# A change to a kernel

A Trainium2 kernel in raw Bass. Each change is traced through the code before it is run; then its result is given, and at the end why.

## The inputs

From the reference program:

~~~python
kernel_name = 'mk_flamingo_gated_d2_seqx_r8_eec3c5'
~~~

The reference program's inputs, by name, type and shape:

~~~text
x: float32 [64, 64, 256]
ctx_2048: float32 [64, 64, 256]
mask_BxSx4224_bf0: bool [64, 64, 528]
g_xattn: float32 [2]
g_ffn: float32 [2]
L0_xattn_wq: float32 [256, 256]
L0_xattn_wk: float32 [256, 256]
L0_xattn_wv: float32 [256, 256]
L0_xattn_wo: float32 [256, 256]
L0_ffn_w1: float32 [682, 256]
L0_ffn_w3: float32 [682, 256]
L0_ffn_w2: float32 [256, 682]
L1_xattn_w: float32 [256]
L1_xattn_u: float32 [256]
L1_ffn_router_w: float32 [256, 8]
L1_ffn_shared_gate: float32 [256, 256]
L1_ffn_shared_up: float32 [256, 256]
L1_ffn_shared_down: float32 [256, 256]
L1_ffn_w_gate: float32 [8, 256, 128]
L1_ffn_w_up: float32 [8, 256, 128]
L1_ffn_w_down: float32 [8, 128, 256]
~~~

## The kernel

This version passes the check below. Parts that the changes do not touch are left out, as marked.

~~~python
from contextlib import ExitStack
import concourse.bass as bass
from concourse import mybir
ALU = mybir.AluOpType
ACT = mybir.ActivationFunctionType
AX = mybir.AxisListType
F32 = mybir.dt.float32
F32R = mybir.dt.float32r
P = 128
EPS = 1e-5
# ... lines 11 to 18 stand in the diff
          ("A", "ctxT0"), ("A", "ctxT1"), ("W", "z2T0"), ("W", "z2T1")] + TRANSIT[TRANSIT.index(("A", "scores")):]
CHUNKS = [("M", c) for c in range(10)] + [("A", c) for c in range(6)]
SUMS = [("M", "y"), ("A", "y")]
LAG = {"A": 0, "W": 1, "M": 2}
class Turn:
    def __init__(self, i, blocks, fixed):
        self.i, self.fixed = i, fixed
        self.on = {s: not fixed or 0 <= i - lag < blocks for s, lag in LAG.items()}
        self.blocks = blocks
        self.second = fixed and i == 1
        self.closing = fixed and i == blocks
        self.last = fixed and i == blocks + 1
    def count(self, stage, per, k):
        if self.fixed:
            return (self.i - LAG[stage]) * per + k
        return self.i * per + (k - LAG[stage] * per)
    def shared(self, order, name, bank=None):
# ... lines 36 to 43 left out
        if self.fixed:
# ... lines 45 to 47 left out
    def before(self, order):
        if self.fixed:
            return sum(min(max(self.i - LAG[s], 0), self.blocks) for s, _ in order)
        return self.i * len(order) - sum(LAG[s] for s, _ in order)
def build(nc, x, ctx_in, g_xattn, g_ffn, wqT, wkT, wvT, woT, w1T, w3T, w2T, decay, bonus, router,
          s_gate, s_up, s_down, e_gate, e_up, e_down, out, comb_dram):
    B, S, D = x.shape
    HID = w1T.shape[1]
    E, _, F = e_gate.shape
    NT = 4
    TOK = NT * P
    NB = B * S // TOK
    NS = TOK // S
    KH = D // P
    HC = -(-HID // P)
    HR = HID - (HC - 1) * P
    HALF = P // 2
    assert HR <= HALF
    SC = s_gate.shape[1] // P
    MC = SC + E
    S1 = S + 1
    SCALE = float(D) ** -0.5
    assert (S, D, F, KH, HC, MC) == (64, 256, P, 2, 6, 10)
# ... lines 71 to 77 stand in the diff
        def sem(name):
            return stack.enter_context(nc.semaphore(name))
        transit = [stack.enter_context(nc.psum_tensor(f"transit{n}", [P, TOK], F32)) for n in range(2)]
        gate_ps = [stack.enter_context(nc.psum_tensor(f"gate_ps{n}", [P, TOK], F32)) for n in range(2)]
        up_ps = [stack.enter_context(nc.psum_tensor(f"up_ps{n}", [P, TOK], F32)) for n in range(2)]
        sums = [stack.enter_context(nc.psum_tensor(f"sums{n}", [P, TOK], F32)) for n in range(2)]
        qkv_h = sb("qkv_h", [P, 3, KH, D], F32R)
        qkv_l = sb("qkv_l", [P, 3, KH, D], F32R)
        wo = sb("wo", [P, KH, D])
        w13 = sb("w13", [P, 2, KH, HC * P], F32R)
        w2 = sb("w2", [P, HC, D], F32R)
# ... lines 89 to 92 left out
        down_h = sb("down_h", [P, MC, D], F32R)
        down_l = sb("down_l", [P, MC, D], F32R)
        RW = P // NT
        route_w = sb("route_w", [P, KH, RW])
        ident = sb("ident", [P, P])
# ... lines 98 to 101 left out
        before = sb("before", [P, E, E])
# ... lines 103 to 112 left out
        xa = sb("xa", [P, NT, D])
        ctx_tok = sb("ctx_tok", [P, NT * D])
        probs = ctx_tok[:, 0:TOK].rearrange("p (t k) -> p t k", t=NT)
        probsT = ctx_tok[:, TOK:2 * TOK]
        ctx_row = ctx_tok[:, :].rearrange("p (t d) -> p t d", t=NT)
        vals = sb("vals", [P, NT, 2, D])
        keys = sb("keys", [P, KH, NT, 4, S])
        zqo = sb("zqo", [P, NT * D])
        za_row = zqo[:, :].rearrange("p (t d) -> p t d", t=NT)
        qo = zqo[:, :].rearrange("p (h n) -> p h n", h=KH)
# ... lines 123 to 135 left out
        x2 = sb("x2", [P, NT, D])
# ... lines 137 to 141 left out
        grow = sb("grow", [2, D], F32R)
        pos_no = sb("pos_no", [2, S], mybir.dt.int32)
        minus_pos = sb("minus_pos", [2, S], F32R)
        grow_raw, grow_rest = x2[0:2, 0], x2[0:2, 1]
        wk = sb("wk", [P, KH * 7 * wide])
        wk_parts = wk[:, :].rearrange("p (h c n) -> p h c n", h=KH, c=7)
        zw_row = wk[:, 4 * wide:4 * wide + NT * D].rearrange("p (t d) -> p t d", t=NT)
# ... lines 149 to 156 left out
        def seqs(h, c, first):
            return flat(h, c).rearrange("p (b s) -> p b s", b=NS)[:, :, first:first + S]
        EK, EV, QS, PS = range(4)
        late = sb("late", [P, 3 * NT * D])
        x3, out_row = (late[:, n * NT * D:(n + 1) * NT * D].rearrange("p (t d) -> p t d", t=NT) for n in range(2))
        comb_sb = late[:, 2 * NT * D:].rearrange("p (a n) -> p a n", a=2)
        assert 2 * TOK == NT * D and MC * D <= 3 * NT * D
# ... lines 164 to 168 left out
        pinv = sb("pinv", [P, NT])
        beats, ties = (flat(1, c)[:, 0:NT * E * E].rearrange("p (r e f) -> p r e f", r=NT, e=E) for c in (5, 6))
        ranks = sb("ranks", [P, NT, E])
        combine = sb("combine", [P, E, NT])
        combT_sb = flat(0, 6)[0:NT * E, 0:P]
        logitsT = flat(1, 4)[:, 0:P]
        act_sb = sb("act_sb", [P, 2, TOK])
# ... lines 176 to 181 stand in the diff
        abs_set, abs_w2_set, abs_all, tern_chain, tern_set = (
# ... lines 183 to 189 stand in the diff
        bn_seen = sem("bn_seen")
        mv_done = {"A": sem("mv_done_a"), "W": sem("mv_done_w")}
        var_done = {"A": sem("var_done_a"), "W": sem("var_done_w")}
        rstd_done = {"A": sem("rstd_done_a"), "W": sem("rstd_done_w")}
        shift_done = {"A": sem("shift_done_a"), "W": sem("shift_done_w")}
        z_done = {"A": sem("z_done_a"), "W": sem("z_done_w")}
        za_h_set, zm_h_set, smax_set, nsmax_set, rinv_set, rgain_set, vw_set = (
            sem("za_h_set"), sem("zm_h_set"), sem("smax_set"), sem("nsmax_set"), sem("rinv_set"), sem("rgain_set"), sem("vw_set"))
        chan_chain, chan_exp, chan_set, grow_high, grow_set, pos_zero, pos_set = (
            sem("chan_chain"), sem("chan_exp"), sem("chan_set"), sem("grow_high"), sem("grow_set"), sem("pos_zero"), sem("pos_set"))
        q_done, p_done, ev_set, num_set, den_set, dinv_set, yw_set = (
            sem("q_done"), sem("p_done"), sem("ev_set"), sem("num_set"), sem("den_set"), sem("dinv_set"), sem("yw_set"))
        lmax_set, pexp_set, route_chain, combine_set, combT_out = (
            sem("lmax_set"), sem("pexp_set"), sem("route_chain"), sem("combine_set"), sem("combT_out"))
        rows_kept = sem("rows_kept")
        comb_in = [sem(f"comb_in{n}") for n in range(2)]
        up_full, tanh_done, gated_one, gated, weighted, hid_h_set, hid_l_set, down_done, sums_free = (
            sem("up_full"), sem("tanh_done"), sem("gated_one"), sem("gated"), sem("weighted"), sem("hid_h_set"),
            sem("hid_l_set"), sem("down_done"), sem("sums_free"))
        def bank_of(use):
            return TRANSIT.index(use) % 2
        def wait_full(eng, t, stage, name):
            n = bank_of((stage, name))
            eng.wait_ge(t_full[n], t.shared(TRANSIT, (stage, name), n))
            return transit[n]
        def wait_taken(eng, t, stage, *names, claims=None):
            last = {bank_of((stage, name)): name for name in names}
            for n, name in last.items():
                if claims is None or n != bank_of(claims):
                    eng.wait_ge(t_free[n], t.shared(TRANSIT, (stage, name), n))
        def free_of(stage, name):
            return t_free[bank_of((stage, name))]
# ... lines 222 to 227 left out
        def wait_back(eng, s, t, chunk, back):
            n = chunk_no(t, chunk) - back
            if not t.fixed or n > 0:
# ... lines 231 to 233 left out
        def recurrence_out(t):
            return (xa, za_h, za_l) if t.closing else (x2, zm_h, zm_l)
# ... lines 236 to 247 left out
        n_qkv, n13, n2, MW = 3 * KH * D, 2 * KH * HID, HC * D, MC * D
        raw_qkv = wk[:, 0:n_qkv]
        raw13 = wk[:, n_qkv:n_qkv + n13].rearrange("p (w k e) -> p w k e", w=2, k=KH)
        raw2 = wk[:, n_qkv + n13:n_qkv + n13 + n2].rearrange("p (c e) -> p c e", c=HC)
        raw_gate, raw_up = (wk[:, n_qkv + n * MW:n_qkv + (n + 1) * MW] for n in range(2))
        raw_down = late[:, 0:MW]
        assert MW <= n13 and n_qkv + 2 * MW <= KH * 7 * wide
        spare13 = wk[:, n_qkv + n13 + n2:n_qkv + n13 + n2 + KH * HID].rearrange("p (k e) -> p k e", k=KH)
        spare2 = wk[:, 0:n2].rearrange("p (c e) -> p c e", c=HC)
        assert n_qkv + n13 + n2 + KH * HID <= KH * 7 * wide and n2 <= n_qkv
        SPLITS = {name: n + 1 for n, name in enumerate(("wq", "wk", "wv", "down", "gate", "up"))}
        flat4 = "p k c f -> p (k c f)"
        parts = {
            "gate": (raw_gate, gate_h[:].rearrange(flat4), gate_l[:].rearrange(flat4)),
            "up": (raw_up, up_h[:].rearrange(flat4), up_l[:].rearrange(flat4)),
            "down": (raw_down, down_h[:].rearrange("p c e -> p (c e)"), down_l[:].rearrange("p c e -> p (c e)")),
        }
# ... lines 265 to 279 stand in the diff
                full = (HC - 1) * P
                sp.dma_start(raw2[:, 0:HC - 1], w2T[0:full].rearrange("(c p) e -> p c e", p=P)).then_inc(tern_in, 16)
                sp.wait_ge(pads_set, 2)
                sp.dma_start(raw2[0:HR, HC - 1], w2T[full:HID]).then_inc(tern_in, 16)
                sp.dma_start(decay_sb[:], decay.rearrange("(h p) -> p h", p=P), allow_slow_non_contiguous=True).then_inc(consts_in, 16)
                sp.dma_start(bonus_sb[:], bonus.rearrange("(h p) -> p h", p=P), allow_slow_non_contiguous=True).then_inc(consts_in, 16)
# ... lines 286 to 292 stand in the diff
                sp.dma_start(down[:, SC:MC], e_down.rearrange("e f d -> f e d")).then_inc(down_in, 16)
                sp.wait_ge(abs_w2_set, 1)
                sp.dma_start(raw2[HALF:HALF + HR, HC - 1], w2T[full:HID]).then_inc(tail_in, 16)
                for n, (raw, shared, expert, s) in enumerate(((raw_gate, s_gate, e_gate, gate_in), (raw_up, s_up, e_up, up_in))):
                    sp.wait_ge(tern_set, n + 2)
                    four = raw.rearrange("p (k c f) -> p k c f", k=KH, c=MC)
                    for k in range(KH):
                        sp.dma_start(four[:, k, 0:SC], shared[k * P:(k + 1) * P].rearrange("p (c f) -> p c f", f=P)).then_inc(s, 16)
                        sp.dma_start(four[:, k, SC:MC], expert[:, k * P:(k + 1) * P].rearrange("e p f -> p e f")).then_inc(s, 16)
            def turn(t):
                first = t.fixed and t.i == 0
                if first:
                    sp.dma_start(xa[:], x_rows[0]).then_inc(x_in, 16)
                    attention_weights()
                if t.second:
                    sp.wait_ge(low_set, SPLITS["down"])
                    sp.dma_start(attention_rows(t), x_rows[t.i]).then_inc(x_in, 16)
                if t.on["A"]:
# ... lines 311 to 318 stand in the diff
                if first:
                    other_weights()
                if t.on["M"]:
                    wait_taken(sp, t, "M", "combT")
                    if not t.fixed or t.count("M", 1, 0) > 0:
                        for half in comb_in:
                            sp.wait_ge(half, t.count("M", 8 * E, 0))
                    sp.dma_start(comb_dram.rearrange("e (r n) -> (e r) n", r=NT), combT_sb).then_inc(combT_out, 16)
                    sp.wait_ge(combT_out, t.count("M", 16, 16))
                    for c in range(SC, MC):
                        n = scaled_chunk(t, c)
                        if not t.fixed or n > 2:
# ... lines 331 to 333 left out
                    sp.dma_start(out_rows[t.i - LAG["M"]], out_row[:]).then_inc(out_done, 16)
            turns(sp, turn, turn, turn, turn)
            sp.wait_ge(out_done, 16 * NB)
            sp.wait_ge(combT_out, 16 * NB)
        @block.tensor
        def _(pe):
            pe.wait_ge(consts_set, 2)
            def keep_clock(count):
                for _ in range(count):
                    nc.tensor.matmul(up_ps[1][:, 0:P], ones[:], ones[:], start=True, stop=True)
            def weights_split(name):
                pe.wait_ge(low_set, SPLITS[name])
            def abs_sums():
                pe.wait_ge(abs_set, 4)
                pe.wait_ge(abs_w2_set, 1)
                nc.tensor.matmul(gate_ps[0][:, 0:3], ones[:], abs_sum[:], start=True, stop=True).then_inc(abs_all, 1)
            def claim(t, stage, name):
                n = bank_of((stage, name))
                before_me = t.shared(TRANSIT, (stage, name), n) - 1
                if not t.fixed or before_me > 0:
                    pe.wait_ge(t_free[n], before_me)
                return transit[n], t_full[n]
            def turn_rows(t, stage, name, source, h):
                bank, full = claim(t, stage, name)
                for r in range(NT):
                    last = nc.tensor.transpose(bank[:, r * P:(r + 1) * P], source[:, r, h * P:(h + 1) * P], ident[:])
                last.then_inc(full, 1)
            def split_product(o, lhs, rhs, first, final, group=True):
                (lh, ll), (rh, rl) = lhs, rhs
                pairs = [(lh, rh)] + ([(lh, rl)] if rl is not None else []) + ([(ll, rh)] if ll is not None else [])
                for n, (a, b) in enumerate(pairs):
                    last = nc.tensor.matmul(o, a, b, start=first and n == 0, stop=final and n == len(pairs) - 1,
                                            skip_group_check=not group)
                return last
            def context_T(t):
                pe.wait_ge(ctx_row_in, t.count("A", 16, 16))
# ... lines 370 to 375 left out
            def keys_T(t):
                pe.wait_ge(z_done["W"], t.count("W", 2, 1))
                if t.fixed and t.i == LAG["W"]:
                    pe.wait_ge(grow_set, 1)
                    pe.wait_ge(pos_set, 1)
                for h in range(KH):
                    bank, full = claim(t, "W", f"z2T{h}")
                    for r in range(NT):
                        nc.tensor.matmul(bank[:, r * P:(r + 1) * P], zw_row[:, r, h * P:(h + 1) * P], ident[:], start=r == 0, stop=False,
                                         is_transpose=True, skip_group_check=True)
                    nc.tensor.matmul(bank[:], grow[:, h * P:(h + 1) * P], minus_pos[:].unsqueeze(1).broadcast_to([2, NS, S]),
                                     start=False, stop=True, skip_group_check=True).then_inc(full, 1)
            def q_and_k(t):
                wait_taken(pe, t, "A", "z0T0", "z0T1", claims=("A", "q0"))
                for w, name in enumerate("qk"):
                    if t.fixed and t.i == 0:
                        weights_split(f"w{name}")
                    for m in range(KH):
                        bank, full = claim(t, "A", f"{name}{m}")
                        cols = slice(m * P, (m + 1) * P)
                        for k in range(KH):
                            last = split_product(bank[:], (qkv_h[:, w, k, cols], qkv_l[:, w, k, cols]),
                                                 (za_h[:, k], za_l[:, k]), k == 0, k == KH - 1)
                        last.then_inc(full, 1)
            def values(t):
                if t.fixed and t.i == 0:
                    weights_split("wv")
                for pair in range(2):
                    bank, full = claim(t, "A", f"v{pair}")
                    for r in range(2):
                        rows_ = slice((2 * pair + r) * P, (2 * pair + r + 1) * P)
                        for k in range(KH):
# ... lines 408 to 413 stand in the diff
                for r in range(NT):
                    for q in range(2):
                        for h in range(KH):
                            last = nc.tensor.matmul(
                                bank[q * S:(q + 1) * S, r * P:(r + 1) * P], qo[:, h, (2 * r + q) * S:(2 * r + q + 1) * S],
                                keys[:, h, r, 2 * q:2 * q + 2].rearrange("p c s -> p (c s)"), start=h == 0, stop=h == KH - 1)
                last.then_inc(full, 1)
            def probs_T(t):
                wait_taken(pe, t, "A", "scores", claims=("A", "pT"))
                bank, full = claim(t, "A", "pT")
                for r in range(NT):
# ... lines 425 to 450 stand in the diff
                for pair in range(2):
                    bank, full = claim(t, "W", f"yT{pair}")
                    for r in range(2):
                        for h in range(KH):
                            last = nc.tensor.transpose(bank[:, r * D + h * P:r * D + (h + 1) * P],
                                                       vw[:, h, (2 * pair + r) * P:(2 * pair + r + 1) * P], ident[:])
                    last.then_inc(full, 1)
            def route(t):
                wait_taken(pe, t, "W", "z3T0", "z3T1", claims=("W", "route"))
                if t.fixed and t.i == LAG["W"]:
                    pe.wait_ge(route_in, 16)
                bank, full = claim(t, "W", "route")
# ... lines 463 to 468 left out
                last.then_inc(full, 1)
            def logits_T(t):
                wait_taken(pe, t, "W", "route", claims=("W", "logits"))
                bank, full = claim(t, "W", "logits")
                nc.tensor.transpose(bank[:, 0:P], logitsT, ident[:]).then_inc(full, 1)
            def up(t, chunk):
# ... lines 475 to 477 left out
                if stage == "M":
                    _, z_h, z_l = experts_in(t)
                    for ps, wh, wl in ((gate_ps, gate_h, gate_l), (up_ps, up_h, up_l)):
# ... lines 481 to 483 left out
                else:
                    if c == 0:
                        wait_taken(pe, t, "A", "z1T0", "z1T1")
                        if t.fixed and t.i == 0:
                            pe.wait_ge(tern_set, 3)
                    cols = slice(c * P, (c + 1) * P)
                    for w, ps in enumerate((gate_ps,) if is_tail(chunk) else (gate_ps, up_ps)):
                        for k in range(KH):
                            last = split_product(ps[pos][:], (w13[:, w, k, cols], None), (za_h[:, k], za_l[:, k]),
                                                 k == 0, k == KH - 1)
                last.then_inc(up_full, 1)
            def combine_T(t):
                pe.wait_ge(combine_set, t.count("M", 1, 1))
                bank, full = claim(t, "M", "combT")
                nc.tensor.transpose(bank[0:NT * E, 0:P], combine[:].rearrange("p e r -> p (e r)"), ident[:]).then_inc(full, 1)
            def down(t, chunk):
# ... lines 500 to 504 left out
                if c == 0:
                    n = t.shared(SUMS, (stage, "y")) - 1
                    if not t.fixed or n > 0:
                        pe.wait_ge(sums_free, n)
                w = (down_h[:, c], down_l[:, c]) if stage == "M" else (w2[:, c], None)
                for r in range(NT):
                    rows_ = slice(r * P, (r + 1) * P)
                    hid = hid_h[:, pos, rows_], None if is_tail(chunk) else hid_l[:, pos, rows_]
                    last = split_product(sums[r // 2][:, (r % 2) * D:(r % 2 + 1) * D], hid, w, c == 0 and r % 2 == 0, final, group=False)
                last.then_inc(down_done, 1)
            def turn(t):
                first, t1 = t.fixed and t.i == 0, Turn(1, NB, True)
# ... lines 517 to 520 left out
                def m_down(*chunks):
                    for c in chunks if m else ():
                        down(t, ("M", c))
                def f_up(c):
                    up(t, ("A", c))
                    if c >= 2:
                        down(t, ("A", c - 2))
                if t.fixed and t.i == LAG["M"]:
                    weights_split("up")
# ... lines 530 to 535 stand in the diff
                    combine_T(t)
                m_up(2)
                m_down(0)
                if w:
                    keys_T(t)
# ... lines 541 to 547 stand in the diff
                if first:
                    keep_clock(6)
                q_and_k(t)
                values(t)
                m_down(3)
                scores(t)
# ... lines 554 to 570 stand in the diff
                m_down(6)
                if first:
                    keep_clock(30)
                z_T(t, "A", "z1T", za_row, 2)
                m_up(9)
                m_down(7)
                if first:
                    keep_clock(6)
                f_up(0)
                m_down(8)
# ... lines 581 to 583 left out
                m_down(9)
# ... lines 585 to 590 left out
                if first:
# ... lines 592 to 597 left out
                else:
                    keep_clock(3)
                down(t, ("A", HC - 1))
            def second(t):
                def f_up(c):
                    up(t, ("A", c))
                    if c >= 2:
                        down(t, ("A", c - 2))
                q_and_k(t)
                values(t)
                keep_clock(6)
# ... lines 609 to 620 stand in the diff
                f_up(0)
                f_up(1)
                f_up(2)
                y_T(t)
                for c in range(3, HC - 1):
                    f_up(c)
                z_T(t, "W", "z3T", zw_row, 2)
# ... lines 628 to 632 left out
            def closing(t):
# ... lines 634 to 636 left out
                def m_down(*chunks):
                    for c in chunks:
                        down(t, ("M", c))
# ... lines 640 to 642 left out
                m_down(0)
                keys_T(t)
                for c in range(3, MC - 1):
                    m_up(c)
                    m_down(c - 2)
                y_T(t)
                m_up(MC - 1)
                m_down(MC - 3)
                z_T(t, "W", "z3T", zw_row, 2)
                m_down(MC - 2)
                route(t)
                m_down(MC - 1)
# ... lines 655 to 666 left out
        def _(act):
            def high(name):
                act.wait_ge(*loaded[name])
                raw, high_part, _ = parts[name]
                nc.scalar.activation(high_part, raw, ACT.Copy).then_inc(high_set, 1)
# ... lines 672 to 677 left out
            def high_parts(t, stage, which, dst, done):
                for h in range(KH):
                    bank = wait_full(act, t, stage, f"{which}{h}")
                    nc.scalar.activation(dst[:, h], bank[:], ACT.Copy).then_inc(done, 1)
            def context_T(t):
                if not t.fixed or t.i > 0:
                    act.wait_ge(vw_set, t.count("A", 1, 0))
                for h in range(KH):
                    bank = wait_full(act, t, "A", f"ctxT{h}")
                    nc.scalar.activation(keys[:, h, :, 1:3].rearrange("p t c s -> p t (c s)"),
                                         bank[:].rearrange("p (t n) -> p t n", t=NT), ACT.Copy).then_inc(free_of("A", f"ctxT{h}"), 1)
            def keep_context(t):
                if t.on["W"]:
                    wait_full(act, t, "W", "yT1")
                for h in range(KH):
                    last = nc.scalar.activation(vw[:, h].rearrange("p (t n) -> p t n", t=NT),
                                                keys[:, h, :, 1:3].rearrange("p t c s -> p t (c s)"), ACT.Copy)
                last.then_inc(vw_set, 1)
            def keep_rows(t):
# ... lines 697 to 699 left out
                nc.scalar.activation(x3.rearrange("p t d -> p (t d)"), x2[:].rearrange("p t d -> p (t d)"), ACT.Copy).then_inc(rows_kept, 1)
            def queries(t):
                for m in range(KH):
                    bank = wait_full(act, t, "A", f"q{m}")
                    nc.scalar.activation(qo[:, m], bank[:], ACT.Copy).then_inc(free_of("A", f"q{m}"), 1)
            def own_keys(t):
                for m in range(KH):
                    bank = wait_full(act, t, "A", f"k{m}")
                    nc.scalar.activation(keys[:, m, :, 0:4:3], bank[:].rearrange("p (t q s) -> p t q s", t=NT, q=2),
                                         ACT.Copy).then_inc(free_of("A", f"k{m}"), 1)
            def values(t):
                for pair in range(2):
                    bank = wait_full(act, t, "A", f"v{pair}")
                    for q in range(2):
                        half = slice(q * S, (q + 1) * S)
                        last = nc.scalar.activation(vals[half, 2 * pair:2 * pair + 2, q],
                                                    bank[half].rearrange("p (r d) -> p r d", r=2), ACT.Copy)
                    last.then_inc(free_of("A", f"v{pair}"), 1)
            def softmax(t):
                bank = wait_full(act, t, "A", "scores")
                act.wait_ge(nsmax_set, t.count("A", 1, 1))
                for r in range(NT):
                    last = nc.scalar.activation(probs[:, r], bank[:, r * P:(r + 1) * P], ACT.Exp, bias=nsmax[:, r:r + 1],
                                                scale=SCALE, accum_out=psum_row[:, r:r + 1])
                last.then_inc(free_of("A", "scores"), 1)
# ... lines 725 to 734 stand in the diff
                for h in range(KH):
                    bank = wait_full(act, t, "W", f"z2T{h}")
                    if not t.fixed or t.count("W", 1, 0) > 0:
                        act.wait_ge(yw_set, t.count("W", KH, h + 1 - KH))
                    nc.scalar.activation(seqs(h, EK, 1), bank[:].rearrange("p (b s) -> p b s", b=NS), ACT.Exp).then_inc(free_of("W", f"z2T{h}"), 1)
            def keep_logits(t):
                bank = wait_full(act, t, "W", "route")
                nc.scalar.activation(logitsT, bank[:, 0:P], ACT.Copy).then_inc(free_of("W", "route"), 1)
# ... lines 743 to 745 left out
            def squash(t, chunk):
# ... lines 747 to 751 left out
                nc.scalar.activation(act_sb[0:n, pos], gate_ps[pos][0:n], ACT.Tanh,
                                     scale=0.5 if stage == "M" else half_s[0:n, 0:1]).then_inc(tanh_done, 1)
            def combine_T(t):
                bank = wait_full(act, t, "M", "combT")
                if not t.fixed or t.count("M", 1, 0) > 0:
                    act.wait_ge(combT_out, t.count("M", 16, 0))
                nc.scalar.activation(combT_sb, bank[0:NT * E, 0:P], ACT.Copy).then_inc(free_of("M", "combT"), 1)
            def high_hidden(t, chunk):
# ... lines 760 to 767 left out
                nc.scalar.activation(hid_h[0:n, pos], act_sb[0:n, pos], ACT.Copy).then_inc(hid_h_set, 1)
            def turn(t):
                first, t1 = t.fixed and t.i == 0, Turn(1, NB, True)
# ... lines 771 to 774 left out
                def m_chunk(c, high=True):
                    if m:
                        if c >= 1 and high:
                            high_hidden(t, ("M", c - 1))
                        squash(t, ("M", c))
                def f_chunk(c):
                    squash(t, ("A", c))
# ... lines 782 to 789 stand in the diff
                if m:
                    combine_T(t)
                if w:
                    normalise(t, "W", 1, x2, zw_row, rstd_w, shift_w)
                m_chunk(2)
# ... lines 795 to 800 stand in the diff
                queries(t)
                own_keys(t)
                values(t)
                if first:
                    act.wait_ge(tern_in, 64)
                    act.wait_ge(low_set, SPLITS["wv"])
                    nc.scalar.activation(spare2, raw2, ACT.Abs, accum_out=abs_sum[:, 2:3]).then_inc(abs_w2_set, 1)
                    act.wait_ge(consts_in, 80)
                    nc.scalar.activation(gains[:], gains[:], ACT.Tanh).then_inc(gains_set, 1)
                    act.wait_ge(chan_set, 1)
                    nc.scalar.activation(gamma[:], gamma[:], ACT.Exp).then_inc(chan_exp, 1)
                    nc.scalar.activation(fade[:], fade[:], ACT.Exp).then_inc(chan_exp, 1)
                    nc.scalar.activation(grow[:], grow_raw, ACT.Copy).then_inc(grow_high, 1)
# ... lines 814 to 821 stand in the diff
                m_chunk(7)
                normalise(t, "A", 2, xa, za_row, rstd_a, shift_a)
                m_chunk(8)
                high_parts(t, "A", "z1T", za_h, za_h_set)
                if first:
                    high("gate")
                m_chunk(9)
                if m:
                    high_hidden(t, ("M", MC - 1))
                if first:
# ... lines 832 to 834 left out
                if first:
                    high("up")
                f_chunk(2)
                f_chunk(3)
                if w:
                    normalise(t, "W", 2, x2, zw_row, rstd_w, shift_w)
                f_chunk(4)
                if first:
# ... lines 843 to 852 left out
                if first:
# ... lines 854 to 856 left out
                keep_context(t)
            def second(t):
                rows = attention_rows(t)
                queries(t)
                own_keys(t)
                normalise(t, "W", 1, x2, zw_row, rstd_w, shift_w)
                values(t)
# ... lines 864 to 871 stand in the diff
                for c in range(1, HC):
                    if c == HC - 1:
                        high_parts(t, "W", "z3T", zm_h, zm_h_set)
                    squash(t, ("A", c))
                    high_hidden(t, ("A", c - 1))
                    if c == 4:
                        normalise(t, "W", 2, x2, zw_row, rstd_w, shift_w)
# ... lines 879 to 883 left out
            def closing(t):
# ... lines 885 to 891 left out
                normalise(t, "W", 1, x2, zw_row, rstd_w, shift_w)
# ... lines 893 to 913 left out
        def _(pool):
# ... lines 915 to 922 left out
            nc.gpsimd.iota(pos_no[:], [[-1, S]], base=0, channel_multiplier=0).then_inc(pos_zero, 1)
            nc.gpsimd.memset(ident[:], 0.0).then_inc(ident_zero, 1)
# ... lines 925 to 928 left out
            nc.gpsimd.affine_select(out=ident[:], in_=ident[:], compare_op=ALU.not_equal, fill=1.0, base=0,
# ... lines 930 to 956 left out
            def turn(t):
# ... lines 958 to 990 left out
                for c in range(HC - 1):
                    if w and c == 2:
                        row_factors(t, "W", 2, mv_w, nmean_w, var_w, rstd_w, shift_w)
                    if t.fixed and t.i == 0 and c == 3:
# ... lines 995 to 1034 left out
        def _(dve):
            def low(name):
                raw, high_part, low_part = parts[name]
# ... lines 1038 to 1049 left out
            def fade_rows():
# ... lines 1051 to 1058 left out
                nc.vector.tensor_scalar(grow_raw, grow[:].bitcast(F32), ident[0:2, 0:1], None, ALU.mult).then_inc(chan_chain, 1)
                dve.wait_ge(chan_chain, 5)
                nc.vector.scalar_tensor_tensor(grow[:], grow_rest, ident[0:2, 1:2], grow_raw, ALU.mult, ALU.add).then_inc(grow_set, 1)
# ... lines 1062 to 1067 left out
            def ternary_scales():
# ... lines 1069 to 1071 left out
                abs_tot = gate_ps[0][:, 0:3]
                nc.vector.tensor_scalar(scales[:], abs_tot, 1.0 / (HID * D), None, ALU.mult)
                nc.vector.tensor_scalar(half_s[:], abs_tot, 0.5 / (HID * D), None, ALU.mult)
                nc.vector.tensor_scalar(neg_half_s[:], abs_tot, -0.5 / (HID * D), None, ALU.mult).then_inc(tern_chain, 1)
# ... lines 1076 to 1080 left out
            TERNARY = [
                ([(w13[:, 0, :, 0:HID], slice(0, HID))], raw13[:, 0], spare13),
                ([(w13[:, 1, :, 0:LAST], slice(0, LAST)), (w13[:, 0, :, LAST + HALF:LAST + HALF + HR], slice(LAST, HID))],
                 raw13[:, 1], spare13),
                ([(w2[:], slice(0, D))], raw2, spare2),
# ... lines 1086 to 1108 left out
            def statistics(t, stage, n, rows_in, bn, mv):
                if not t.fixed or t.count(stage, 2, n) > 1:
# ... lines 1111 to 1119 left out
            def low_parts(t, stage, which, high_part, low_part, done_high, n, per):
                for h in range(KH):
                    bank = wait_full(dve, t, stage, f"{which}{h}")
                    dve.wait_ge(done_high, t.count(stage, per, n + h + 1))
                    nc.vector.tensor_tensor(low_part[:, h], bank[:], high_part[:, h].bitcast(F32),
                                            ALU.subtract).then_inc(free_of(stage, f"{which}{h}"), 1)
            def row_max(t):
                bank = wait_full(dve, t, "A", "scores")
# ... lines 1128 to 1130 left out
            def row_scale(t):
                wait_taken(dve, t, "A", "scores")
# ... lines 1133 to 1135 left out
            def add_attention(t):
                xa = attention_rows(t)
                dve.wait_ge(rgain_set, t.count("A", 1, 1))
                for pair in range(2):
                    bank = wait_full(dve, t, "A", f"wo{pair}")
                    for r in range(2):
                        row = 2 * pair + r
                        last = nc.vector.scalar_tensor_tensor(xa[:, row], bank[:, r * D:(r + 1) * D], rgain[:, row:row + 1],
                                                              xa[:, row], ALU.mult, ALU.add)
                    last.then_inc(free_of("A", f"wo{pair}"), 1)
            def add_sums(t, stage, gain, rows_in, rows_out):
# ... lines 1147 to 1149 left out
                if stage == "M" and (not t.fixed or t.count("M", 1, 0) > 0):
                    dve.wait_ge(out_done, t.count("M", 16, 0))
                for pair in range(2):
                    two = slice(2 * pair, 2 * pair + 2)
                    last = nc.vector.scalar_tensor_tensor(rows_out[:, two].rearrange("p r d -> p (r d)"), sums[pair][:], gain,
                                                          rows_in[:, two].rearrange("p r d -> p (r d)"), ALU.mult, ALU.add)
                last.then_inc(sums_free, 1)
            def gate(t, chunk):
# ... lines 1158 to 1161 left out
                ups = gate_ps[pos][HALF:P] if is_tail(chunk) else up_ps[pos][:]
                nc.vector.scalar_tensor_tensor(mine, mine, 1.0, gate_ps[pos][0:hidden_rows(chunk)], ALU.add, ALU.mult).then_inc(gated_one, 1)
# ... lines 1164 to 1192 left out
            def add_recurrence(t):
                rows_out = recurrence_out(t)[0]
                for pair in range(2):
                    bank = wait_full(dve, t, "W", f"yT{pair}")
                    two = slice(2 * pair, 2 * pair + 2)
                    last = nc.vector.scalar_tensor_tensor(rows_out[:, two].rearrange("p r d -> p (r d)"), bank[:], gains[:, 1:2],
                                                          x2[:, two].rearrange("p r d -> p (r d)"), ALU.mult, ALU.add)
                    last.then_inc(free_of("W", f"yT{pair}"), 1)
            def route(t):
                bank = wait_full(dve, t, "W", "logits")
                scores = bank[:, 0:P].rearrange("p (r a) -> p r a", r=NT)[:, :, 0:E]
# ... lines 1204 to 1208 left out
                chained(nc.vector.tensor_reduce(lmax[:], scores, AX.X, ALU.max))
                nc.vector.tensor_tensor(pexp[:], scores, lmax[:].unsqueeze(2).broadcast_to([P, NT, E]), ALU.subtract).then_inc(free_of("W", "logits"), 1)
# ... lines 1211 to 1225 left out
            def turn(t):
                first, t1 = t.fixed and t.i == 0, Turn(1, NB, True)
# ... lines 1228 to 1231 left out
                if w:
                    dve.wait_ge(sums_free, t.before(SUMS))
                    statistics(t, "W", 1, x2, bn_w, mv_w)
                m_gate(0)
                dve.wait_ge(x_in, t.count("A", 16, 16))
                statistics(t, "A", 1, xa, bn_a, mv_a)
                if first:
                    for name in ("wq", "wk", "wv"):
# ... lines 1240 to 1248 left out
                if first:
# ... lines 1250 to 1259 left out
                if first:
# ... lines 1261 to 1271 left out
                wait_taken(dve, t, "A", "wo0", "wo1")
                statistics(t, "A", 2, xa, bn_a, mv_a)
                if first:
# ... lines 1275 to 1293 left out
                if first:
                    low("gate")
                    gate(t, ("A", 2))
                    dve.wait_ge(x_in, t1.count("A", 16, 16))
                    statistics(t1, "A", 1, attention_rows(t1), bn_a, mv_a)
                if w:
                    wait_taken(dve, t, "W", "yT0", "yT1")
                    statistics(t, "W", 2, x2, bn_w, mv_w)
                for c in range(3 if first else 2, HC - 1):
# ... lines 1303 to 1307 left out
                if first:
# ... lines 1309 to 1311 left out
                add_sums(t, "A", gain_f[:, 0:1], xa, x2)
            def second(t):
                rows = attention_rows(t)
                dve.wait_ge(sums_free, t.before(SUMS))
                statistics(t, "W", 1, x2, bn_w, mv_w)
# ... lines 1317 to 1327 left out
                wait_taken(dve, t, "A", "wo0", "wo1")
# ... lines 1329 to 1343 left out
                wait_taken(dve, t, "W", "yT0", "yT1")
                statistics(t, "W", 2, x2, bn_w, mv_w)
# ... lines 1346 to 1351 left out
                add_sums(t, "A", gain_f[:, 0:1], rows, x2)
            def closing(t):
# ... lines 1354 to 1357 left out
                statistics(t, "W", 1, x2, bn_w, mv_w)
# ... lines 1359 to 1381 left out
                wait_taken(dve, t, "W", "yT0", "yT1")
# ... lines 1383 to 1414 left out
~~~

## The check

Each version is built for the chip and then run in the instruction-level simulator with its race detector on. The run must end, and the outputs must be finite and agree with the reference within bounds. A version can fail by a data race, a semaphore race, a deadlock, NaN or inf, wrong values, a read of memory that it has not written, or a refusal by the build. The simulator fills memory that was never written with NaN and refuses most reads of bytes that still belong to an earlier tile.

## Change 1, to the kernel above

~~~diff
--- before.py
+++ after.py
@@ -11,8 +11,8 @@
 GAMMA_LEAST, GAMMA_MOST = -60.0, 56.0
 TRANSIT = [
     ("A", "ctxT0"), ("A", "ctxT1"), ("M", "combT"), ("W", "z2T0"), ("W", "z2T1"), ("A", "z0T0"), ("A", "z0T1"),
-    ("A", "q0"), ("A", "q1"), ("A", "k0"), ("A", "k1"), ("A", "v0"), ("A", "v1"), ("A", "scores"), ("A", "pT"),
-    ("A", "oT0"), ("A", "oT1"), ("A", "wo0"), ("A", "wo1"), ("A", "z1T0"), ("A", "z1T1"), ("W", "yT0"), ("W", "yT1"),
+    ("A", "q0"), ("A", "q1"), ("A", "k0"), ("A", "k1"), ("A", "v0"), ("A", "v1"),
+    ("A", "scores"), ("A", "u0"), ("A", "u1"), ("A", "pT"), ("A", "wo0"), ("A", "wo1"), ("A", "z1T0"), ("A", "z1T1"), ("W", "yT0"), ("W", "yT1"),
     ("W", "z3T0"), ("W", "z3T1"), ("W", "route"), ("W", "logits"),
 ]
 SECOND = [("A", "z0T0"), ("A", "z0T1"), ("A", "q0"), ("A", "q1"), ("A", "k0"), ("A", "k1"), ("A", "v0"), ("A", "v1"),
@@ -71,7 +71,6 @@
     def rows(a):
         return a.rearrange("b s d -> (b s) d").rearrange("(n t p) d -> n p t d", t=NT, p=P)
     x_rows, ctx_rows, out_rows = rows(x), rows(ctx_in), rows(out)
-    ctx_seqs = ctx_in.rearrange("(n t q) s d -> n q s t d", t=NT, q=2)
     with ExitStack() as stack:
         def sb(name, shape, dt=F32):
             return stack.enter_context(nc.sbuf_tensor(name, shape, dt))
@@ -176,6 +175,7 @@
         hid_h = sb("hid_h", [P, 2, TOK], F32R)
         hid_l = sb("hid_l", [P, 2, TOK], F32R)
         consts_in, wo_in, route_in = sem("consts_in"), sem("wo_in"), sem("route_in")
+        fuse_turned, fuse_kept, fuse_done = sem("fuse_turned"), sem("fuse_kept"), sem("fuse_done")
         qkv_in = [sem(f"{name}_in") for name in ("wq", "wk", "wv")]
         tern_in, gate_in, up_in, down_in = sem("tern_in"), sem("gate_in"), sem("up_in"), sem("down_in")
         ident_zero, consts_set, gains_set, scan_set = sem("ident_zero"), sem("consts_set"), sem("gains_set"), sem("scan_set")
@@ -183,7 +183,7 @@
             sem("abs_set"), sem("abs_w2_set"), sem("abs_all"), sem("tern_chain"), sem("tern_set"))
         pads_set, high_set, low_set = sem("pads_set"), sem("high_set"), sem("low_set")
         tail_in = sem("tail_in")
-        x_in, ctx_row_in, ctx_val_in, out_done = sem("x_in"), sem("ctx_row_in"), sem("ctx_val_in"), sem("out_done")
+        x_in, ctx_row_in, out_done = sem("x_in"), sem("ctx_row_in"), sem("out_done")
         t_full = [sem(f"t_full{n}") for n in range(2)]
         t_free = [sem(f"t_free{n}") for n in range(2)]
         bn_done = {"A": sem("bn_done_a"), "W": sem("bn_done_w")}
@@ -265,15 +265,19 @@
         for n, name in enumerate(("wq", "wk", "wv")):
             parts[name] = (raw_qkv[:, n * KH * D:(n + 1) * KH * D], qkv_h[:, n].rearrange("p k e -> p (k e)"),
                            qkv_l[:, n].rearrange("p k e -> p (k e)"))
-        loaded = {"wq": (qkv_in[0], 16), "wk": (qkv_in[1], 16), "wv": (qkv_in[2], 16),
+        raw_wv = raw_qkv[:, 2 * KH * D:].rearrange("p (k e) -> p k e", k=KH)
+        wv_turned = x2[:, 0:KH]
+        parts["wv"] = (up_ps[0][:],) + parts["wv"][1:]
+        loaded = {"wq": (qkv_in[0], 16), "wk": (qkv_in[1], 16), "wv": (fuse_done, 1),
                   "gate": (gate_in, 32 * KH), "up": (up_in, 32 * KH), "down": (down_in, 32)}
         block = stack.enter_context(nc.Block())
         @block.sync
         def _(sp):
             def attention_weights():
                 for n, w in enumerate((wqT, wkT, wvT)):
-                    sp.dma_start(parts[f"w{'qkv'[n]}"][0].rearrange("p (k e) -> p k e", k=KH),
+                    sp.dma_start(raw_qkv[:, n * KH * D:(n + 1) * KH * D].rearrange("p (k e) -> p k e", k=KH),
                                  w.rearrange("(k p) e -> p k e", p=P)).then_inc(qkv_in[n], 16)
+                sp.dma_start(wo[:], woT.rearrange("(k p) e -> p k e", p=P)).then_inc(wo_in, 16)
             def other_weights():
                 sp.dma_start(raw13[:, 0], w1T.rearrange("(k p) e -> p k e", p=P)).then_inc(tern_in, 16)
                 sp.dma_start(raw13[:, 1], w3T.rearrange("(k p) e -> p k e", p=P)).then_inc(tern_in, 16)
@@ -286,7 +290,6 @@
                 sp.dma_start(grow_raw, decay.partition_broadcast(2)).then_inc(consts_in, 16)
                 sp.dma_start(gains[:, 0:2], g_xattn.partition_broadcast(P)).then_inc(consts_in, 16)
                 sp.dma_start(gains[:, 2:4], g_ffn.partition_broadcast(P)).then_inc(consts_in, 16)
-                sp.dma_start(wo[:], woT.rearrange("(k p) e -> p k e", p=P)).then_inc(wo_in, 16)
                 sp.dma_start(route_w[:, :, 0:E], router.rearrange("(k p) e -> p k e", p=P)).then_inc(route_in, 16)
                 down = raw_down.rearrange("p (c e) -> p c e", c=MC)
                 sp.dma_start(down[:, 0:SC], s_down.rearrange("(c p) e -> p c e", p=P)).then_inc(down_in, 16)
@@ -311,8 +314,6 @@
                     if not first:
                         sp.wait_ge(rstd_done["A"], t.count("A", 2, 0))
                     sp.dma_start(ctx_row, ctx_rows[t.i]).then_inc(ctx_row_in, 16)
-                    sp.dma_start(vals[S:P, :, 0], ctx_seqs[t.i, 0]).then_inc(ctx_val_in, 16)
-                    sp.dma_start(vals[0:S, :, 1], ctx_seqs[t.i, 1]).then_inc(ctx_val_in, 16)
                     if not first and not t.second:
                         sp.wait_ge(sums_free, t.before(SUMS))
                         sp.dma_start(xa[:], x_rows[t.i]).then_inc(x_in, 16)
@@ -408,6 +409,30 @@
                             last = split_product(bank[:, r * D:(r + 1) * D], (za_h[:, k, rows_], za_l[:, k, rows_]),
                                                  (qkv_h[:, 2, k], qkv_l[:, 2, k]), k == 0, k == KH - 1)
                     last.then_inc(full, 1)
+            def turn_wv():
+                pe.wait_ge(qkv_in[2], 16)
+                for m in range(KH):
+                    for k in range(KH):
+                        last = nc.tensor.transpose(gate_ps[0][:, m * D + k * P:m * D + (k + 1) * P], raw_wv[:, k, m * P:(m + 1) * P], ident[:])
+                last.then_inc(fuse_turned, 1)
+            def fuse_wv_wo():
+                pe.wait_ge(fuse_kept, 1)
+                pe.wait_ge(wo_in, 16)
+                for k in range(KH):
+                    for m in range(KH):
+                        last = nc.tensor.matmul(up_ps[0][:, k * D:(k + 1) * D], wv_turned[:, m, k * P:(k + 1) * P], wo[:, m],
+                                                start=m == 0, stop=m == KH - 1)
+                last.then_inc(fuse_done, 1)
+            def context_out(t):
+                wait_taken(pe, t, "A", "ctxT0", "ctxT1", claims=("A", "u0"))
+                for pair in range(2):
+                    bank, full = claim(t, "A", f"u{pair}")
+                    for r in range(2):
+                        for k in range(KH):
+                            for q in range(2):
+                                last = nc.tensor.matmul(bank[(1 - q) * S:(2 - q) * S, r * D:(r + 1) * D], keys[:, k, 2 * pair + r, 1 + q],
+                                                        wo[:, k], start=k == 0, stop=k == KH - 1)
+                    last.then_inc(full, 1)
             def scores(t):
                 wait_taken(pe, t, "A", "k0", "k1", claims=("A", "scores"))
                 bank, full = claim(t, "A", "scores")
@@ -425,26 +450,15 @@
                     last = nc.tensor.transpose(bank[:, r * P:(r + 1) * P], probs[:, r], ident[:])
                 last.then_inc(full, 1)
             def attend(t):
-                wait_taken(pe, t, "A", "v0", "v1", "pT", claims=("A", "oT0"))
-                pe.wait_ge(ctx_val_in, t.count("A", 32, 32))
-                for h in range(KH):
-                    bank, full = claim(t, "A", f"oT{h}")
-                    for r in range(NT):
-                        for q in range(2):
-                            cols = slice((2 * r + q) * S, (2 * r + q + 1) * S)
-                            last = nc.tensor.matmul(bank[:, cols], vals[:, r, q, h * P:(h + 1) * P], probsT[:, cols],
-                                                    start=True, stop=True)
-                    last.then_inc(full, 1)
-            def project(t):
-                wait_taken(pe, t, "A", "oT0", "oT1", claims=("A", "wo0"))
-                if t.fixed and t.i == 0:
-                    pe.wait_ge(wo_in, 16)
+                wait_taken(pe, t, "A", "v0", "v1", "u0", "u1", "pT", claims=("A", "wo0"))
                 for pair in range(2):
                     bank, full = claim(t, "A", f"wo{pair}")
                     for r in range(2):
-                        for k in range(KH):
-                            last = nc.tensor.matmul(bank[:, r * D:(r + 1) * D], qo[:, k, (2 * pair + r) * P:(2 * pair + r + 1) * P],
-                                                    wo[:, k], start=k == 0, stop=k == KH - 1)
+                        for q in range(2):
+                            tile = 2 * pair + r
+                            cols = slice((2 * tile + q) * S, (2 * tile + q + 1) * S)
+                            last = nc.tensor.matmul(bank[q * S:(q + 1) * S, r * D:(r + 1) * D], probsT[:, cols], vals[:, tile, q],
+                                                    start=True, stop=True)
                     last.then_inc(full, 1)
             def y_T(t):
                 pe.wait_ge(yw_set, t.count("W", KH, KH))
@@ -530,6 +544,7 @@
                 m_up(0)
                 if first:
                     keep_clock(12)
+                    turn_wv()
                 context_T(t)
                 m_up(1)
                 if m:
@@ -541,7 +556,8 @@
                 m_up(3)
                 m_down(1)
                 if first:
-                    keep_clock(10)
+                    fuse_wv_wo()
+                    keep_clock(4)
                 z_T(t, "A", "z0T", za_row, 1)
                 m_up(4)
                 m_down(2)
@@ -554,17 +570,13 @@
                 if t.fixed and t.i == 0:
                     abs_sums()
                 m_up(5)
-                if first:
-                    keep_clock(10)
+                context_out(t)
+                m_down(4)
                 probs_T(t)
-                m_down(4)
                 if first:
                     keep_clock(3)
                 attend(t)
                 m_up(6)
-                if first:
-                    keep_clock(3)
-                project(t)
                 m_up(7)
                 m_down(5)
                 m_up(8)
@@ -609,12 +621,11 @@
                 context_T(t)
                 keys_T(t)
                 scores(t)
-                keep_clock(10)
+                context_out(t)
+                keep_clock(4)
                 probs_T(t)
                 keep_clock(3)
                 attend(t)
-                keep_clock(3)
-                project(t)
                 keep_clock(30)
                 z_T(t, "A", "z1T", za_row, 2)
                 keep_clock(6)
@@ -725,10 +736,17 @@
             def probs_T(t):
                 bank = wait_full(act, t, "A", "pT")
                 nc.scalar.activation(probsT, bank[:], ACT.Copy).then_inc(free_of("A", "pT"), 1)
-            def attend(t):
-                for h in range(KH):
-                    bank = wait_full(act, t, "A", f"oT{h}")
-                    nc.scalar.activation(qo[:, h], bank[:], ACT.Copy).then_inc(free_of("A", f"oT{h}"), 1)
+            def keep_wv():
+                act.wait_ge(fuse_turned, 1)
+                nc.scalar.activation(wv_turned, gate_ps[0][:].rearrange("p (m e) -> p m e", m=KH), ACT.Copy).then_inc(fuse_kept, 1)
+            def context_out(t):
+                for pair in range(2):
+                    bank = wait_full(act, t, "A", f"u{pair}")
+                    for q in range(2):
+                        half = slice((1 - q) * S, (2 - q) * S)
+                        last = nc.scalar.activation(vals[half, 2 * pair:2 * pair + 2, q],
+                                                    bank[half].rearrange("p (r d) -> p r d", r=2), ACT.Copy)
+                    last.then_inc(free_of("A", f"u{pair}"), 1)
             def key_weights(t):
                 if t.fixed and t.i == LAG["W"]:
                     act.wait_ge(scan_set, 1)
@@ -782,8 +800,9 @@
                     if c >= 1:
                         high_hidden(t, ("A", c - 1))
                 if first:
-                    for name in ("wq", "wk", "wv"):
-                        high(name)
+                    high("wq")
+                    high("wk")
+                    keep_wv()
                 m_chunk(0)
                 context_T(t)
                 m_chunk(1)
@@ -795,6 +814,8 @@
                 if w:
                     key_weights(t)
                 normalise(t, "A", 1, xa, za_row, rstd_a, shift_a)
+                if first:
+                    high("wv")
                 m_chunk(3)
                 high_parts(t, "A", "z0T", za_h, za_h_set)
                 m_chunk(4)
@@ -814,8 +835,8 @@
                 m_high(4)
                 softmax(t)
                 m_chunk(5, high=False)
+                context_out(t)
                 probs_T(t)
-                attend(t)
                 if first:
                     high("down")
                 m_chunk(6)
@@ -864,8 +885,8 @@
                 context_T(t)
                 key_weights(t)
                 softmax(t)
+                context_out(t)
                 probs_T(t)
-                attend(t)
                 normalise(t, "A", 2, rows, za_row, rstd_a, shift_a)
                 high_parts(t, "A", "z1T", za_h, za_h_set)
                 squash(t, ("A", 0))
~~~

### Trace

1. The hunks, in order.
   - TRANSIT: oT0 and oT1 leave; u0 and u1 come in after scores.
   - `ctx_seqs` goes.
   - New semaphores `fuse_turned`, `fuse_kept`, `fuse_done`; `ctx_val_in` goes.
   - `raw_wv` views the wv third of `raw_qkv`; `wv_turned = x2[:, 0:KH]`; the source of "wv" becomes `up_ps[0]`, gated by `fuse_done`.
   - The `wo` DMA moves into `attention_weights`.
   - The two context DMAs into `vals` go.
   - PE gains `turn_wv`, `fuse_wv_wo` and `context_out`; `attend` now writes wo0/wo1 and `project` goes.
   - The PE order changes in the turn and in `second`.
   - ACT gains `keep_wv` and `context_out`, loses `attend`, and issues `high("wv")` later.

2. Algebra and shapes of the fusion. `turn_wv` transposes `raw_wv[:, k, m*P:(m+1)*P]` into `gate_ps[0][:, m*D + k*P ...]`, so the four blocks fill 512 fp32 columns, one bank. `wv_turned[:, m, k*P:(k+1)*P]` has value channel m on its partitions and input chunk k on its columns. Against `wo[:, m]`, summed over m = 0, 1, it gives chunk k of WvT·WoT at `up_ps[0][:, k*D:(k+1)*D]`. That is the "p (k e)" layout which `qkv_h[:, 2]` takes. Context values were raw rows that met `wo` after attention; now they meet it before. The product is the same.

3. Does the new TRANSIT shift banks? Indices: scores 13, u0 14, u1 15, pT 16, wo0 17, wo1 18. Before the change they were scores 13, pT 14, oT0 15, oT1 16, wo0 17. The length is unchanged, so later names keep their parity, and each claim on PE has one ACT or DVE release. PE's printed order in the turn is scores, u0/u1, pT, wo0/wo1, and `second` matches. ACT frees u before pT in both.

4. `context_out` layout. For q = 0 the output partitions are 64 to 127 from `keys[:, k, tile, 1]`, copied to `vals[S:P, ..., 0]`, where the first removed DMA wrote. For q = 1 they are 0 to 63 from slot 2, into `vals[0:S, ..., 1]`, where the second wrote. The k loop is outside q, so two groups are open in one bank, on partitions 64–127 and 0–63. The Trainium skill's PSUM page says that groups in different quadrants of one bank are independent. When r = 1 starts, r = 0 has finished, and clearing bits leaves data. Closed.

5. Does `attend` still see all its inputs? Its wait names "v0", "v1", "u0", "u1", "pT", each released by the ACT copy into `vals` or `probsT`. `wait_taken` keeps the last name per bank: v0 (11) bank 1, v1 (12) bank 0, u0 bank 0, u1 bank 1, pT bank 0. That leaves u1 on bank 1 and pT on bank 0, less the bank that wo0 (17) claims, which is bank 1, and `claim` waits on that one. The removed `ctx_val_in` wait has no remaining target.

6. Could the fusion deadlock? PE: `turn_wv`, `context_T`, ..., `fuse_wv_wo`, `z_T`. ACT: `high("wq")`, `high("wk")`, `keep_wv`, `context_T`, `normalise`, `high("wv")`. `fuse_wv_wo` needs `fuse_kept` and `wo_in`; the `wo` DMA is issued without a wait in `attention_weights`. DVE issues `statistics(t, "A", 1, ...)` before its three `low` calls, so its place there does not hold back `normalise`. The definition of `row_factors` is left out. No cycle appears in the printed lines.

7. PSUM and raw reuse. `up_ps[0]` is read by the high and low copies, and PE reaches "A" up chunks only after `weights_split("wv")` in `values`. `keep_clock` uses `up_ps[1]`. `abs_sums` overwrites `gate_ps[0]` after PE waited on `fuse_kept`, hence after ACT's read. `spare2` over `wk[:, 0:n2]` is written after `low_set` reaches SPLITS["wv"], later than `turn_wv`. These close.

8. The bytes of `wv_turned`. It is `x2[:, 0:KH]`, all 128 partitions, rows 0 and 1 of NT. Who else holds these bytes in turn 0? The unchanged line `grow_raw, grow_rest = x2[0:2, 0], x2[0:2, 1]` puts two constant rows on partitions 0 and 1 of exactly those rows. `sp.dma_start(grow_raw, decay.partition_broadcast(2)).then_inc(consts_in, 16)` writes `x2[0:2, 0]`, 256 fp32 on each of two partitions. `keep_wv` writes 512 fp32 on every partition, these included, and `fuse_wv_wo` reads them as lhsT.

9. Is that DMA ordered against `keep_wv`? SP in turn 0 issues the x rows, the weights, the context rows, then `other_weights()`. Before `grow_raw` that function waits only `sp.wait_ge(pads_set, 2)`; `abs_w2_set` and `tern_set` come after it. No printed wait on `fuse_kept` or `fuse_done` precedes the DMA on SP. The increments of `pads_set` are on lines left out; the name and the use before the `raw2` tail load point at padding, and nothing printed links it to the fusion.

10. Is it ordered the other way, with `keep_wv` after the DMA? ACT waits `fuse_turned` only. PE's `turn_wv` waits `qkv_in[2]` at 16, after `consts_set` at 2, which is not `consts_in`. The first ACT wait on `consts_in` printed is `act.wait_ge(consts_in, 80)`, after `values`, far behind `keep_wv`. The DMA engine and ACT therefore write the same bytes with no edge in either direction, and PE's stationary read is likewise unordered with the DMA.

11. Would either order be harmless? If the DMA lands first, `keep_wv` overwrites decay, and `nc.scalar.activation(grow[:], grow_raw, ACT.Copy)` takes Wv entries. If it lands between the copy and the fusion, two rows of `wv_turned` become decay. Only a landing after the PE read is benign, and no wait enforces it. Landing in that last window would still leave an unordered pair.

12. Weighing. The layout, bank parity, PSUM groups and queue order hold in the printed code. The collision on `x2[0:2, 0]` does not close: SP's `grow_raw` load against ACT's `wv_turned` write and PE's read. With a race detector on, the forecast is a data race in turn 0, ahead of any comparison of values; wrong values are second. The one reservation is the unseen producer of `pads_set`.

Verdict before the run: it fails with a data race (chance of passing: 5 in 100).

### Result

The version failed with a data race.

~~~text
RaceCondition: Single-core race (core 0)
WRITE(x2) without proper synchronization with prior op WRITE(x2) that updates consts_in to 48, but this WRITE only waited on consts_in >= 0. The prior op is SDMA packets on HWDGE queue of SP (qSPDynamicHW) engines 0,1 (#12 on engine 0).
Prior Instruction I-65 :  SP DMACopy out=[dt.float32@x2_set:[[1024, 2], [1, 256]]] in=[dt.float32@in_L1_xattn_w_set:[[0, 2], [1, 256]]] queue=qSPDynamicHW mode=Copy oob_is_err=True cce_op=AluOpType.bypass single_packet=False ant_dge_precooked=True  update:S[consts_in]+=16
Current Instruction I-2817 : ACT Activation wait:S[fuse_turned]>=1 out=[dt.float32@x2_set:[[1024, 128], [1, 512]]] in=[dt.float32@gate_ps0_set:[[512, 128], [1, 512]], 0, 1, 0] func=ActivationFunctionType.Copy  update:S[fuse_kept]++1
~~~

## Trying a fix

Steps 8 to 10 found this fault. The prior write, I-65, is the `grow_raw` load from decay, taking `consts_in` to 48; the current write, I-2817, is `keep_wv`, waiting only on `fuse_turned`. The scratch needs bytes no constant load shares: `x2` rows 2 and 3 avoid both `grow_raw` and `grow_rest` without delaying SP's queue.

~~~diff
--- before.py
+++ after.py
@@ -267,5 +267,5 @@
                            qkv_l[:, n].rearrange("p k e -> p (k e)"))
         raw_wv = raw_qkv[:, 2 * KH * D:].rearrange("p (k e) -> p k e", k=KH)
-        wv_turned = x2[:, 0:KH]
+        wv_turned = x2[:, KH:2 * KH]
         parts["wv"] = (up_ps[0][:],) + parts["wv"][1:]
         loaded = {"wq": (qkv_in[0], 16), "wk": (qkv_in[1], 16), "wv": (fuse_done, 1),
~~~

Rows 2 and 3 hold 512 floats per partition, exactly the transposed weights, and no printed turn-0 user touches them before `add_sums`, which comes after the split of "wv". The decay rows stay in rows 0 and 1, so no ordering with their load is needed. No count or allocation changes. The remaining risks are a left-out user of these rows and a fault elsewhere in the fusion that the race hid; passing is likelier than not. Chance of passing: 80 in 100.

The patched version passed the check.

The run confirms that the race is gone and that the fusion passes the check with its scratch moved; the patched version was not run on a chip. The patch cures the fault: the load and the copy now use disjoint bytes, so no wait is added, and no overlap or part of the change is given up. The printed lines show no other place to mend. That no left-out line touches rows 2 and 3 while the scratch is in use is supported by the run alone.

## Why change 1 failed

A DMA's write and an engine's write to the same bytes need an order between them; the rule comes from the message and the code. Before the change nothing put the turned weights in `x2`, so the constant rows needed no order against such a copy.

A chip is exposed too. By the Trainium skill's DMA page only the full semaphore count shows that data has landed, so a late load can put decay into `wv_turned`, and an early one loses `grow_raw`. Which happens was not run.

The trace in hindsight. The forecast was right, and by the reported pair. Steps 8 to 10 decided it, and they hold.

The reservation about the unseen producer of `pads_set` (steps 9 and 12) is settled for the reported pair: the checker found no order between the load and the copy. Step 6 found no cycle in the printed lines and could not speak for the left-out ones; the patched version's pass settles that for the simulator, along with the parity, PSUM group and reuse closings of steps 3 to 5 and 7. The PE read of `wv_turned` against the load, named in step 10, is not in the message; the patched version lacks that overlap as well.

To carry over. When a change borrows a slice of an existing SBUF buffer as scratch, list every other name that views those bytes, including small constant rows loaded by DMA, and find an order between their reads and writes and those of the scratch wherever at least one of the two writes, and see that no value still needed is overwritten; or take bytes that none of them uses while the scratch is in use.
